# A change to a kernel

A Trainium2 kernel in raw Bass. Each change is traced through the code before it is run; then its result is given, and at the end why.

## The inputs

From the reference program:

~~~python
kernel_name = 'mk_recurrent_d2_jaxref_r8_3e0e69'
~~~

The reference program's inputs, by name, type and shape:

~~~text
L0_attn_x: float32 [8, 512, 128]
L0_attn_Wq: float32 [128, 128]
L0_attn_bq: float32 [128]
L0_attn_Wk: float32 [128, 128]
L0_attn_bk: float32 [128]
L0_attn_Wv: float32 [128, 128]
L0_attn_bv: float32 [128]
L0_attn_Wo: float32 [128, 128]
L0_attn_bo: float32 [128]
L0_ffn_ln_w: float32 [128]
L0_ffn_ln_b: float32 [128]
L0_ffn_router_w: float32 [128, 8]
L0_ffn_gate_w: float32 [8, 128, 256]
L0_ffn_up_w: float32 [8, 128, 256]
L0_ffn_down_w: float32 [8, 256, 128]
L0_ffn_sh_gate: float32 [128, 256]
L0_ffn_sh_up: float32 [128, 256]
L0_ffn_sh_down: float32 [256, 128]
L1_attn_W_in: float32 [128, 256]
L1_attn_conv_w: float32 [256, 1, 4]
L1_attn_conv_b: float32 [256]
L1_attn_W_x: float32 [256, 40]
L1_attn_W_dt: float32 [8, 256]
L1_attn_b_dt: float32 [256]
L1_attn_A_log: float32 [256, 16]
L1_attn_D: float32 [256]
L1_attn_W_out: float32 [256, 128]
L1_ffn_w_gate: int32 [384, 128]
L1_ffn_w_up: int32 [384, 128]
L1_ffn_w_down: int32 [128, 384]
~~~

## The kernel

This version passes the check below. Parts that the changes do not touch are left out, as marked.

~~~python
import concourse.bass as bass
from concourse import mybir
from contextlib import ExitStack
def attention_moe_mamba_ffn(nc, t, out):
    fp32 = mybir.dt.float32
    i32 = mybir.dt.int32
    u32 = mybir.dt.uint32
    ALU = mybir.AluOpType
    ACT = mybir.ActivationFunctionType
    X = mybir.AxisListType.X
    ds = bass.ds
    P = 128
    NB, L, D = t["x"].shape
    TPB = L // P
    NT = NB * TPB
    NE = t["router"].shape[1]
    I = t["gate"].shape[2]
    KI = I // P
    SLOT_TILES = NT + NE
    LN_EPS = 1e-5
    DI = t["W_in"].shape[1]
    KH = DI // P
    NS = t["A_log"].shape[1]
    TAPS = t["conv_w"].shape[1]
    RX = t["W_x"].shape[1]
    RDT = RX - 2 * NS
    HID = t["wg"].shape[1]
    KF = HID // P
    DEQUANT = 1.0 / 127.0
    A_LOG_MAX = 80.0
    ctx = ExitStack()
    with ctx:
        def sb(name, shape, dt=fp32):
            return ctx.enter_context(nc.sbuf_tensor(name, shape, dt))
        def sem(name):
            return ctx.enter_context(nc.semaphore(name))
        xs_dram = nc.dram_tensor("xs_dram", [SLOT_TILES * P, D], fp32, kind="Internal").ap()
        ys_dram = nc.dram_tensor("ys_dram", [SLOT_TILES * P, D], fp32, kind="Internal").ap()
        bt_dram = nc.dram_tensor("bt_dram", [NB, NS, L], fp32, kind="Internal").ap()
        x_all = sb("x_all", [P, NT, D])
        res_all = sb("res_all", [P, NT, D])
        xnT_all = sb("xnT_all", [P, NB * L])
        nfT_all = sb("nfT_all", [P, NB * L])
        nf_all = sb("nf_all", [P, NT, D])
        vo_all = sb("vo_all", [P, NT, D])
        attn_all = sb("attn_all", [P, NT, D])
# ... lines 47 to 55 stand in the diff
        b_dt = sb("b_dt", [P, KH])
        A = sb("A", [P, KH, NS])
        Dcol = sb("Dcol", [P, KH])
        W_out = sb("W_out", [P, KH, D])
        W_outD = sb("W_outD", [P, KH, D])
        wgu = sb("wgu", [P, 2 * HID])
        wd = sb("wd", [P, KF, D])
        wi = nf_all[:, :, :].rearrange("p j d -> p (j d)")[:, 0:3 * HID].bitcast(i32)
        xn1T_all = vo_all[:, :, :].rearrange("p j d -> p (j d)")
        layer0 = ctx.enter_context(ExitStack())
        def sb(name, shape, dt=fp32):
            return layer0.enter_context(nc.sbuf_tensor(name, shape, dt))
# ... lines 68 to 80 left out
        ident = const[:, 0:P]
        lower = const[:, P:2 * P]
        ones = const[:, 2 * P:3 * P]
# ... lines 84 to 86 left out
        bank = [psum[:, i, :] for i in range(8)]
        s_passed = sem("waits_passed")
        def alone(eng):
            eng.sem_inc(s_passed, 1)
        s_w = sem("weights_loaded")
# ... lines 92 to 102 stand in the diff
            link(nc.vector.tensor_tensor(mean, me, mo, ALU.add))
            link(nc.vector.tensor_scalar(mean, mean, 0.5, None, ALU.mult))
            link(nc.vector.tensor_tensor(tmp, me, mo, ALU.subtract))
            link(nc.vector.tensor_tensor(tmp, tmp, tmp, ALU.mult))
            link(nc.vector.tensor_tensor(var, st[:, :, 2], st[:, :, 5], ALU.add))
            link(nc.vector.tensor_scalar(var, var, 1.0 / D, None, ALU.mult))
            link(nc.vector.scalar_tensor_tensor(var, tmp, 0.25, var, ALU.mult, ALU.add))
        with ExitStack() as ph:
            def sb1(name, shape, dt=fp32):
                return ph.enter_context(nc.sbuf_tensor(name, shape, dt))
# ... lines 113 to 115 left out
            std = sb1("std", [P, 2, NT])
# ... lines 117 to 121 left out
            half = sb1("half", [P, NT])
            eq = sb1("eq", [P, NT, NE])
            first = sb1("first", [P, NT])
# ... lines 125 to 135 left out
            S = {n: sem("p1_" + n) for n in
# ... lines 137 to 158 left out
            block = ph.enter_context(nc.Block())
            @block.sync
            def _(sp):
                for b in range(NB):
                    sp.dma_start(x_all[:, b * TPB:(b + 1) * TPB, :],
                                 t["x"][b].rearrange("(j p) d -> p j d", p=P)).then_inc(s_x[b], 16)
                sp.wait_ge(s_w, 16 * 12)
                for dst, src in [(WqT[:, :], t["WqT"]), (WkT[:, :], t["WkT"]),
                                 (shgu[:, 0:I], t["sh_gate"]), (shgu[:, I:2 * I], t["sh_up"]),
                                 (shdown[:, :, :], t["sh_down"].rearrange("(k p) h -> p k h", p=P)),
                                 (gud[:, :, 0:I], t["gate"].rearrange("e h i -> h e i")),
                                 (gud[:, :, I:2 * I], t["up"].rearrange("e h i -> h e i")),
                                 (gud[:, :, 2 * I:2 * I + D], t["down"][:, 0:P, :].rearrange("e p h -> p e h")),
                                 (gud[:, :, 2 * I + D:WE], t["down"][:, P:2 * P, :].rearrange("e p h -> p e h"))]:
                    sp.dma_start(dst, src).then_inc(s_we, 16)
                sp.wait_ge(s_zero, 1)
                z4 = xs_dram.rearrange("(a p r) d -> a p (r d)", a=4, p=P)
                for a in range(4):
                    sp.dma_start(z4[a], zeros[:, :]).then_inc(s_zd, 16)
                sp.wait_ge(s_zd, 64)
            @block.gpsimd
            def _(pool):
                nc.gpsimd.memset(eps[:, :], LN_EPS).then_inc(s_eps, 1)
                nc.gpsimd.memset(bvb[:, :], 1.0).then_inc(s_ones, 1)
                nc.gpsimd.memset(zeros[:, :], 0.0).then_inc(s_zero, 1)
                nc.gpsimd.memset(W_dt[:, :], 0.0)
                pool.wait_ge(s_ones, 1)
                pool.wait_ge(s_w, 16 * 12)
                nc.gpsimd.tensor_scalar(bvb[:, :], bvb[:, :], cols[:, 4:5], None, ALU.mult).then_inc(s_bvb, 1)
            @block.tensor
            def _(pe):
# ... lines 190 to 245 left out
            def _(act):
# ... lines 247 to 261 left out
                def half_scores(b):
                    act.wait_ge(S["top"], b + 1)
                    nc.scalar.activation(half[:, b * TPB:(b + 1) * TPB], top[:, b * TPB:(b + 1) * TPB], ACT.Tanh,
                                         scale=0.5).then_inc(S["half"], 1)
                def scaled(b):
                    act.wait_ge(S["score"], b + 1)
                    act.wait_ge(S["nf_ps"], b + 1)
                    for i in tiles(b):
                        ins = nc.scalar.activation(nf_all[:, i, :], bank[bN[b % 2]][:, cols4(i)], ACT.Copy,
                                                   scale=score[:, i:i + 1])
# ... lines 272 to 292 left out
            def _(dve):
                n = [0]
                def link(ins):
                    n[0] += 1
                    ins.then_inc(s_dve, 1)
                    dve.wait_ge(s_dve, n[0])
                def norms(b):
                    dve.wait_ge(s_rs, 1)
                    for i in tiles(b):
                        ins = nc.vector.tensor_scalar(res_all[:, i, :], x_all[:, i, :], mean_r[:, i:i + 1],
                                                      rstd1[:, i:i + 1], ALU.subtract, ALU.mult)
                    ins.then_inc(S["xn"], 1)
# ... lines 305 to 400 left out
        with ExitStack() as ph:
            def sb3(name, shape, dt=fp32):
                return ph.enter_context(nc.sbuf_tensor(name, shape, dt))
# ... lines 404 to 421 left out
            S = {n: sem("p3_" + n) for n in names}
            s_sc = sem("p3_scattered")
            s_cr = sem("p3_credits_given")
            def at(b, n, c):
                return (b + 1) * names[n] + c
            UN = 4
            over = xnT_all[:, :]
            xs_t = over[:, 0:UN * D].rearrange("p (u d) -> p u d", d=D)
            xT = over[:, 512:512 + 2 * P].rearrange("p (u s) -> p u s", s=P)
            th = over[:, 768:768 + 2 * I].rearrange("p (u i) -> p u i", i=I)
            ha = over[:, 1280:1280 + I]
            hm = over[:, 1536:1536 + 2 * I].rearrange("p (u i) -> p u i", i=I)
            hT = over[:, 2048:2048 + 2 * KI * P].rearrange("p (u k s) -> p u k s", k=KI, s=P)
            yt = over[:, 2560:2560 + UN * D].rearrange("p (u d) -> p u d", d=D)
# ... lines 436 to 441 stand in the diff
            block = ph.enter_context(nc.Block())
            @block.sync
# ... lines 444 to 450 stand in the diff
                                     (A[:, :, :], t["A_log"].rearrange(kh, p=P)),
                                     (Dcol[:, :], t["D"].rearrange("(h p) -> p h", p=P)),
                                     (W_out[:, :, :], t["W_out"].rearrange(kh, p=P)),
                                     (W_dt[0:RDT, :], t["W_dt"])]:
                        sp.dma_start(dst, src).then_inc(s_lw, 16)
                sp.wait_ge(S["k_ps"], at(NB - 1, "k_ps", 1))
# ... lines 457 to 462 stand in the diff
                    sp.dma_start(dst, src).then_inc(s_lw, 16)
                for u in range(SLOT_TILES):
                    if u + UN < SLOT_TILES:
                        sp.wait_ge(E["xT_ps"], u + 1)
                        sp.dma_start(xs_t[:, u % UN, :], slots(xs_dram, u + UN)).then_inc(s_in[u % UN], 16)
                    sp.wait_ge(E["y"], u + 1)
                    sp.dma_start(slots(ys_dram, u), yt[:, u % UN, :]).then_inc(s_out[u % UN], 16)
                for u in range(UN):
                    sp.wait_ge(s_out[u], 16 * (SLOT_TILES // UN))
            @block.gpsimd
            def _(pool):
                for n, per in names.items():
                    pool.sem_inc(S[n], per)
                for i in range(NT):
                    pool.indirect_dma_start(xs_dram, bass.IndirectOffsetOnAxis(ap=pos[:, i:i + 1], axis=0),
                                            nf_all[:, i, :], None).then_inc(s_sc, 16)
                    if i % TPB == TPB - 1:
                        pool.wait_ge(s_sc, (i + 1) * 16)
            @block.tensor
            def _(pe):
# ... lines 483 to 504 left out
                def round_(b, more):
                    def w(n, c):
                        pe.wait_ge(S[n], at(b, n, c))
                    def turn(j):
                        w("p", j + 1)
                        w("pT_sb", j + 1 - 2)
                        for c in range(TPB):
                            ins = nc.tensor.transpose(bank[2 + j % 2][:, c * P:(c + 1) * P],
                                                      PR[:, j % 2, c * P:(c + 1) * P], ident)
                        ins.then_inc(S["pT_ps"], 1)
# ... lines 515 to 565 left out
                    nc.tensor.transpose(bank[u % 2][:, 0:P], xs_t[:, u % UN, :], ident).then_inc(E["xT_ps"], 1)
# ... lines 567 to 620 left out
            def _(act):
# ... lines 622 to 635 left out
                def round_(b, more):
                    def w(n, c):
                        act.wait_ge(S[n], at(b, n, c))
                    def probs(j):
# ... lines 640 to 643 left out
                        nc.scalar.activation(PR[:, j % 2, :], W[:, j % 2, :], ACT.Exp, bias=nbias[:, j:j + 1],
                                             scale=0.1, accum_out=rsum[:, j:j + 1]).then_inc(S["p"], 1)
                    def turned(j):
                        w("pT_ps", j + 1)
                        w("o_ps", j + 1 - 2)
                        nc.scalar.activation(PT[:, j % 2, :, :], bank[2 + j % 2].rearrange("p (c s) -> p c s", s=P),
                                             ACT.Copy).then_inc(S["pT_sb"], 1)
# ... lines 651 to 676 left out
                def x_out(u):
                    act.wait_ge(E["xT_ps"], u + 1)
                    if u >= 2:
                        act.wait_ge(E["gu_ps"], u - 1)
                    nc.scalar.activation(xT[:, u % 2, :], bank[u % 2][:, 0:P], ACT.Copy).then_inc(E["xT"], 1)
# ... lines 682 to 687 left out
                def y_out(u):
                    act.wait_ge(E["y_ps"], u + 1)
                    if u >= UN:
                        act.wait_ge(s_out[u % UN], 16 * (u // UN))
                    nc.scalar.activation(yt[:, u % UN, :], bank[6 + u % 2][:, 0:D], ACT.Copy).then_inc(E["y"], 1)
# ... lines 693 to 698 stand in the diff
                    if u:
                        y_out(u - 1)
                y_out(SLOT_TILES - 1)
            @block.vector
            def _(dve):
                def attended(b):
                    dve.wait_ge(S["rinv"], at(b, "rinv", 1))
                    dve.wait_ge(S["o_ps"], at(b, "o_ps", TPB))
                    nc.vector.tensor_tensor(attn_all[:, ds(b * TPB, TPB), :],
                                            bank[4].rearrange("p (j d) -> p j d", d=D),
                                            rinv[:, :, None].to_broadcast([P, TPB, D]), ALU.mult).then_inc(S["attn"], 1)
                def inverse(b):
                    dve.wait_ge(S["p"], at(b, "p", TPB))
                    dve.wait_ge(S["attn"], at(b, "attn", 0))
                    nc.vector.reciprocal(rinv[:, :], rsum[:, :]).then_inc(S["rinv"], 1)
                def queries(b):
                    dve.wait_ge(S["q_ps"], at(b, "q_ps", 1))
                    dve.wait_ge(S["s_ps"], at(b, "s_ps", 0))
                    nc.vector.tensor_scalar(q_w[:, :], bank[5], cols[:, 0:1], None, ALU.add).then_inc(S["q_sb"], 1)
                def round_(b, first, more):
                    def w(n, c):
                        dve.wait_ge(S[n], at(b, n, c))
                    def theta(j):
# ... lines 722 to 729 left out
                        nc.vector.scalar_tensor_tensor(W[:, j % 2, :], T1[:, j % 2, :], 1.5, U[:, :],
                                                       ALU.mult, ALU.add).then_inc(S["w"], 1)
# ... lines 732 to 747 left out
                    def residual():
                        w("shd_ps", 1)
                        nc.vector.tensor_tensor(res_all[:, ds(b * TPB, TPB), :], res_all[:, ds(b * TPB, TPB), :],
                                                bank[7].rearrange("p (j d) -> p j d", d=D), ALU.add).then_inc(S["res"], 1)
# ... lines 752 to 771 left out
                def hidden(u):
# ... lines 773 to 775 left out
                    nc.vector.scalar_tensor_tensor(ha[:, :], th[:, u % 2, :], 1.0, bank[2 + u % 2][:, 0:I],
                                                   ALU.add, ALU.mult).then_inc(E["ha"], 1)
# ... lines 778 to 782 left out
                def h_out(u):
                    dve.wait_ge(E["hT_ps"], u + 1)
                    if u >= 2:
                        dve.wait_ge(E["y_ps"], u - 1)
# ... lines 787 to 959 stand in the diff
                return ph.enter_context(nc.sbuf_tensor(name, shape, dt))
            NP = NS // 2
            R = 4
            RA = 2
            ON_ACT = (5, 7, 9, 15)
            ON_DVE = tuple(n for n in range(NS) if n not in ON_ACT)
# ... lines 966 to 972 stand in the diff
            dbx = nfT_all[:, :].rearrange("p (r n l) -> p r n l", n=2, l=L)
            dA = psum[:, 0:2 * RA, :].rearrange("p (r n) l -> p r n l", n=2)
            tc_ = sb6("tconv", [P, KH, L])
            xv = sb6("xv", [P, KH, L])
# ... lines 977 to 987 left out
            delta = sb6("delta", [P, 2, KH, L])
            du = sb6("du", [P, 2, KH, L])
            acc = sb6("acc", [P, 2, TPB, D])
            skip_sb = sb6("skip_sb", [P, 2, TPB, D])
# ... lines 992 to 997 stand in the diff
            s_o = sem("p6_out_stored")
            names = {"xv_ps": KH, "yh": KH, "tc": KH, "xv": KH, "ff_ps": KF, "tf": KF, "fa": KF, "hf": KF,
                     "ssm_ps": 1, "ssm": 1, "C_ps": 1, "C": 1, "dn_ps": 1, "tg": 1, "G1": 1, "dt_ps": KH, "rl": KH,
                     "ey": 1, "lg": 1, "e1": 1, "corr": 1, "sp": 1, "delta": 1, "du": 1, "acc_ps": 1, "acc0": 1, "t": 1,
                     "ts": len(ON_ACT), "accP": len(ON_ACT),
                     "dA": 2 * NP, "dbx": 2 * NP, "scan": 2 * NP, "G": NS, "acc": len(ON_DVE) * TPB, "os": 1, "og": 1, "ow": 1}
            S = {n: sem("p6_" + n) for n in names}
            def at(b, n, c):
                return (b + 2) * names[n] + c
            bM, Gb = (4, 5), (6, 7)
# ... lines 1008 to 1024 left out
            block = ph.enter_context(nc.Block())
            @block.sync
            def _(sp):
                def round_(b, p, scan, prep, ahead, end):
                    if prep:
                        sp.wait_ge(S["ssm"], at(b + 1, "ssm", 1))
                        alone(sp)
                        sp.dma_start(bt_dram[ds(b + 1, 1)].rearrange("a n l -> (a n) l"), ssmT[RDT:RDT + NS, :])\
                            .then_inc(s_bst, 16)
                    if end:
                        sp.wait_ge(S["ow"], at(b - 1, "ow", 1))
                        alone(sp)
                        sp.dma_start(out[ds(b - 1, 1)].rearrange("a (j p) d -> p (a j) d", p=P), ow[:, :, :])\
                            .then_inc(s_o, 16)
                    if prep:
# ... lines 1040 to 1045 stand in the diff
                                .then_inc(s_bld[q], 16)
                rounds(sp, round_)
                sp.wait_ge(s_o, 16 * (NB + 1))
            @block.gpsimd
            def _(pool):
                for n, per in names.items():
# ... lines 1052 to 1057 stand in the diff
                    def sum_scaled(c, i):
                        pool.wait_ge(S["ts"], at(c, "ts", i + 1))
                        pool.wait_ge(S["accP"], at(c, "accP", i if i > 1 else 0))
                        if i == 1:
                            pool.wait_ge(S["og"], at(c - 1, "og", 1))
                        nc.gpsimd.tensor_tensor(accP[:, :, :], ts[:, 0, :, :] if i == 1 else accP[:, :, :],
                                                ts[:, i, :, :], ALU.add).then_inc(S["accP"], 2 if i == 1 else 1)
# ... lines 1065 to 1078 left out
                    def softplus_high():
# ... lines 1080 to 1083 left out
                        nc.gpsimd.tensor_tensor(lg[:, :, :], lg[:, :, :], rl[:, :, :], ALU.add).then_inc(S["sp"], 1)
# ... lines 1085 to 1137 left out
            def _(pe):
# ... lines 1139 to 1149 left out
                def round_(b, p, scan, prep, ahead, end):
# ... lines 1151 to 1193 left out
                    def ffn_down():
                        w("hf", KF)
                        for j in range(TPB):
                            for k in range(KF):
# ... lines 1198 to 1203 stand in the diff
                            project(2 * q - 1)
                        if prep:
                            if q == 0:
# ... lines 1207 to 1210 left out
                                dt(0)
                                dt(1)
                            elif q < 5:
# ... lines 1214 to 1224 stand in the diff
            @block.scalar
            def _(act):
                act.wait_ge(s_set, 1)
                def decays(b, p, q):
                    if q == 0:
                        act.wait_ge(S["delta"], at(b, "delta", 1))
                    for h in range(KH):
                        i = 2 * q + h
                        act.wait_ge(S["scan"], at(b, "scan", i + 1 - RA))
                        for k in range(2):
# ... lines 1235 to 1240 stand in the diff
                    nc.scalar.activation(tc_[:, h, :], bank[bM[h]], ACT.Tanh, bias=convb[:, h:h + 1])\
                        .then_inc(S["tc"], 1)
                    act.wait_ge(S["tc"], at(c, "tc", h + 1))
                    nc.scalar.activation(bank[bM[h]], bank[bM[h]], ACT.Identity, bias=convb[:, h:h + 1])\
                        .then_inc(S["yh"], 1)
                def scale_state(c, p, i):
# ... lines 1247 to 1250 left out
                    for j in range(TPB):
                        ins = nc.scalar.activation(ts[:, i, j, :], bank[Gb[n % 2]][:, j * P:(j + 1) * P], ACT.Copy,
                                                   scale=Cc[:, p, j, n:n + 1])
                    ins.then_inc(S["ts"], 1)
                def round_(b, p, scan, prep, ahead, end):
                    def w(n, c):
                        act.wait_ge(S[n], at(b + 1, n, c))
                    def ffn_tanh(k):
                        w("ff_ps", k + 1)
                        w("fa", k)
                        nc.scalar.activation(tf[:, :], bank[bM[0]], ACT.Tanh, scale=0.5).then_inc(S["tf"], 1)
                    def ssm_out():
# ... lines 1263 to 1265 left out
                        nc.scalar.activation(ssmT[0:RX, :], bank[bM[0]][0:RX, :], ACT.Copy).then_inc(S["ssm"], 1)
# ... lines 1267 to 1285 left out
                    def ln_one_plus():
                        w("ey", 1)
                        w("delta", 0)
                        nc.scalar.activation(lg[:, :, :], ab[:, :, :], ACT.Ln, bias=1.0).then_inc(S["lg"], 1)
                    def one_plus():
                        w("ey", 1)
                        w("delta", 0)
                        nc.scalar.activation(e1[:, :, :], ab[:, :, :], ACT.Identity, bias=1.0).then_inc(S["t"], 1)
                    def one_minus():
                        w("t", 1)
                        nc.scalar.activation(e1[:, :, :], e1[:, :, :], ACT.Identity, bias=1.0, scale=-1.0)\
                            .then_inc(S["e1"], 1)
# ... lines 1298 to 1303 left out
                    def gate_tanh():
                        w("dn_ps", 1)
                        w("G1", 0)
                        nc.scalar.activation(tg[:, :], bank[bM[1]], ACT.Tanh).then_inc(S["tg"], 1)
                    for q in range(NP):
# ... lines 1309 to 1317 left out
                            ssm_out()
                            skip_out()
                        elif q == 1:
# ... lines 1321 to 1344 stand in the diff
            @block.vector
# ... lines 1346 to 1351 stand in the diff
                    def ws(n, c):
                        dve.wait_ge(S[n], at(b, n, c))
                    def scans(q):
                        if not scan:
                            return
                        for h in range(KH):
# ... lines 1358 to 1361 left out
                            nc.vector.tensor_tensor_scan(hring[:, i % R, :, :].rearrange("p n l -> p (n l)"),
                                                         dA[:, i % RA, :, :].rearrange("p n l -> p (n l)"),
                                                         dbx[:, i % R, :, :].rearrange("p n l -> p (n l)"),
                                                         0.0, ALU.mult, ALU.add).then_inc(S["scan"], 1)
                    def add_state(b, p, m):
# ... lines 1367 to 1372 left out
                        for j in range(TPB):
                            if i:
                                dve.wait_ge(S["acc"], at(b, "acc", (i - 1) * TPB + j + 1))
                            nc.vector.scalar_tensor_tensor(acc[:, p, j, :], bank[Gb[m % 2]][:, j * P:(j + 1) * P],
                                                           Cc[:, p, j, m:m + 1],
                                                           acc[:, p, j, :] if i else skip_sb[:, p, j, :],
                                                           ALU.mult, ALU.add).then_inc(S["acc"], 1)
                    def conv_gate():
                        w("acc_ps", 0)
                        w("du", 0)
                        for h in range(KH):
                            w("yh", h + 1)
                            nc.vector.scalar_tensor_tensor(xv[:, h, :], tc_[:, h, :], 1.0, bank[bM[h]],
                                                           ALU.add, ALU.mult).then_inc(S["xv"], 1)
# ... lines 1387 to 1394 left out
                            .then_inc(S["hf"], 1)
                    def gate():
                        w("tg", 1)
# ... lines 1398 to 1407 stand in the diff
                            if end:
                                for m in (NS - 2, NS - 1):
                                    if m in ON_DVE:
                                        add_state(b - 1, 1 - p, m)
                        elif scan:
                            for m in (2 * q - 2, 2 * q - 1):
                                if m in ON_DVE:
# ... lines 1415 to 1420 stand in the diff
           "gate": "L0_ffn_gate_w", "up": "L0_ffn_up_w", "down": "L0_ffn_down_w", "sh_gate": "L0_ffn_sh_gate",
           "sh_up": "L0_ffn_sh_up", "sh_down": "L0_ffn_sh_down", "W_in": "L1_attn_W_in", "conv_b": "L1_attn_conv_b",
           "W_x": "L1_attn_W_x", "W_dt": "L1_attn_W_dt", "b_dt": "L1_attn_b_dt", "A_log": "L1_attn_A_log",
           "D": "L1_attn_D", "W_out": "L1_attn_W_out"}
_TRANSPOSED = {"WqT": "L0_attn_Wq", "WkT": "L0_attn_Wk", "WoT": "L0_attn_Wo", "wg": "L1_ffn_w_gate",
               "wu": "L1_ffn_w_up", "wd": "L1_ffn_w_down"}
def _shape_constants(tiles, experts):
    import numpy as np
    p = np.arange(128)
    over = np.ones((128, 1), np.float32)
# ... lines 1431 to 1450 left out
~~~

## The check

Each version is built for the chip and then run in the instruction-level simulator with its race detector on. The run must end, and the outputs must be finite and agree with the reference within bounds. A version can fail by a data race, a semaphore race, a deadlock, NaN or inf, wrong values, a read of memory that it has not written, or a refusal by the build. The simulator fills memory that was never written with NaN and refuses most reads of bytes that still belong to an earlier tile.

## Change 1, to the kernel above

~~~diff
--- before.py
+++ after.py
@@ -47,9 +47,9 @@
         const = sb("const", [P, t["const"].shape[1]])
         psum = ctx.enter_context(nc.psum_tensor("psum", [P, 8, 512], fp32))
         stats = sb("stats", [P, NT, 6])
+        pos = sb("pos", [P, NT], u32)
         W_in = sb("W_in", [P, DI])
         W_taps = sb("W_taps", [P, TAPS, DI])
-        convw = sb("convw", [P, KH, TAPS])
         convb = sb("convb", [P, KH])
         W_x = sb("W_x", [P, KH, RX])
         W_dt = sb("W_dt", [P, DI])
@@ -92,11 +92,12 @@
         s_we = sem("attention_and_expert_weights_loaded")
         s_lw = sem("layer1_weights_loaded")
         s_x = [sem(f"x_loaded_{i}") for i in range(NB)]
+        s_amin = sem("p4_A_bounded")
+        s_aexp = sem("p4_A_exp")
         mean_r = sb("mean_r", [P, NT])
         rstd1 = sb("rstd1", [P, NT])
         rstd12 = sb("rstd12", [P, NT])
         score = sb("score", [P, NT])
-        pos = sb("pos", [P, NT], u32)
         guoff = sb("guoff", [P, SLOT_TILES], i32)
         def mean_var(dve, link, mean, var, tmp, st):
             me, mo = st[:, :, 1], st[:, :, 4]
@@ -436,6 +437,7 @@
             E = {n: sem("p4_" + n) for n in ("xT_ps", "xT", "gu_ps", "th", "ha", "hm", "hT_ps", "hT", "y_ps", "y")}
             s_in = [sem(f"p4_slots_loaded_{i}") for i in range(UN)]
             s_out = [sem(f"p4_slots_stored_{i}") for i in range(UN)]
+            taps_b = nfT_all[:, 0:TAPS * DI]
             gud_flat = gud[:, :, :].rearrange("p e w -> p (e w)")
             def slots(dram, u):
                 return dram[u * P:(u + 1) * P, :]
@@ -444,7 +446,7 @@
             def _(sp):
                 kh = "(h p) a -> p h a"
                 with nc.allow_non_contiguous_dma("columns of small vectors"):
-                    for dst, src in [(W_in[:, :], t["W_in"]), (convw[:, :, :], t["conv_w"].rearrange(kh, p=P)),
+                    for dst, src in [(W_in[:, :], t["W_in"]),
                                      (convb[:, :], t["conv_b"].rearrange("(h p) -> p h", p=P)),
                                      (W_x[:, :, :], t["W_x"].rearrange(kh, p=P)),
                                      (b_dt[:, :], t["b_dt"].rearrange("(h p) -> p h", p=P)),
@@ -457,6 +459,9 @@
                 sp.wait_ge(s_sc, NT * 16)
                 for u in range(UN):
                     sp.dma_start(xs_t[:, u, :], slots(xs_dram, u)).then_inc(s_in[u], 16)
+                sp.wait_ge(S["shg_ps"], at(NB - 1, "shg_ps", KI))
+                sp.dma_start(taps_b, t["conv_w"].rearrange("c k -> (c k)").rearrange("(a n) -> a n", a=1)
+                             .to_broadcast([P, TAPS * DI])).then_inc(s_lw, 16)
                 for dst, src in [(wi[:, 0:HID], t["wg"]), (wi[:, HID:2 * HID], t["wu"]),
                                  (wi[:, 2 * HID:3 * HID].rearrange("p (k d) -> p k d", d=D),
                                   t["wd"].rearrange("(k p) d -> p k d", p=P))]:
@@ -693,6 +698,9 @@
                 x_out(0)
                 x_out(1)
                 for u in range(SLOT_TILES):
+                    if u == 16:
+                        act.wait_ge(s_amin, 1)
+                        nc.scalar.activation(A[:, :, :], A[:, :, :], ACT.Exp).then_inc(s_aexp, 1)
                     tanh(u)
                     if u + 2 < SLOT_TILES:
                         x_out(u + 2)
@@ -787,173 +795,33 @@
                     nc.vector.tensor_copy(hT[:, u % 2, :, :],
                                           bank[4 + u % 2][:, 0:KI * P].rearrange("p (k s) -> p k s", s=P))\
                         .then_inc(E["hT"], 1)
+                def layer1_weights(k):
+                    if k == 0:
+                        dve.wait_ge(s_lw, 16 * 12)
+                        nc.vector.tensor_scalar(A[:, :, :], A[:, :, :], A_LOG_MAX, None, ALU.min).then_inc(s_amin, 1)
+                        nc.vector.tensor_scalar(convb[:, :], convb[:, :], 0.5, None, ALU.mult)
+                    elif k < 5:
+                        d = k - 1
+                        nc.vector.scalar_tensor_tensor(W_taps[:, d, :],
+                                                       taps_b.rearrange("p (c k) -> p k c", k=TAPS)[:, d, :], 0.5,
+                                                       W_in[:, :], ALU.mult, ALU.mult)
+                    elif k < 7:
+                        h = k - 5
+                        nc.vector.tensor_scalar(W_outD[:, h, :], W_out[:, h, :], Dcol[:, h:h + 1], None, ALU.mult)
+                    elif k < 10:
+                        m = slice((k - 7) * 2 * P, (k - 6) * 2 * P)
+                        nc.vector.tensor_scalar(wgu[:, m], wi[:, m], DEQUANT, None, ALU.mult)
+                    elif k == 10:
+                        nc.vector.tensor_scalar(wd[:, :, :].rearrange("p k d -> p (k d)"), wi[:, 2 * HID:3 * HID],
+                                                0.5 * DEQUANT, None, ALU.mult)
+                    elif k == 11:
+                        dve.wait_ge(s_aexp, 1)
+                        nc.vector.tensor_scalar(A[:, :, :], A[:, :, :], -1.0, None, ALU.mult)
                 for u in range(SLOT_TILES):
                     hidden(u)
                     h_out(u)
-        with ExitStack() as ph:
-            def sb5(name, shape, dt=fp32):
-                return ph.enter_context(nc.sbuf_tensor(name, shape, dt))
-            NQ = 2 * TPB
-            moe_w = sb5("moe_w", [P, 2, TPB, D])
-            pos_w = sb5("pos_w5", [P, 2, TPB], u32)
-            gp = sb5("gp", [P, 2, TPB * D])
-            gt = sb5("gt", [P, 2, TPB * D])
-            gg = sb5("gg", [P, TPB * D])
-            sg = sb5("sg", [P, TPB * D])
-            st_w = sb5("st_w", [P, NQ, 6])
-            mean1 = sb5("mean1", [P, NQ])
-            var1 = sb5("var1", [P, NQ])
-            tmp1 = sb5("tmp1", [P, NQ])
-            std1 = sb5("std1", [P, NQ])
-            rs1 = sb5("rs1", [P, NQ])
-            xn1 = sb5("xn1", [P, 2, TPB, D])
-            tapdiag = sb5("tapdiag", [P, KH, TAPS, P])
-            s_diag = sem("p5_tap_diagonals")
-            s_taps = sem("p5_taps_ps")
-            s_pw = [sem(f"p5_pos_ready_{i}") for i in range(2)]
-            s_moe = [sem(f"p5_gathered_{i}") for i in range(2)]
-            s_amin = sem("p5_A_bounded")
-            s_aexp = sem("p5_A_exp")
-            names = {n: 2 for n in ("gp", "gt", "gg", "sg", "x1", "xn", "xT_ps", "xT")}
-            names |= {"bn": 1, "mv": 7, "var": 1, "std": 1, "rs": 1}
-            S = {n: sem("p5_" + n) for n in names}
-            def at(r, n, c):
-                return (r + 1) * names[n] + c
-            block = ph.enter_context(nc.Block())
-            @block.gpsimd
-            def _(pool):
-                for n, per in names.items():
-                    pool.sem_inc(S[n], per)
-                with pool.Fori(0, NB // 2) as r:
-                    for i in range(2):
-                        pool.wait_ge(S["gp"], at(r, "gp", i + 1 - 2))
-                        nc.gpsimd.tensor_copy(pos_w[:, i, :], pos[:, ds((r * 2 + i) * TPB, TPB)]).then_inc(s_pw[i], 1)
-                        pool.wait_ge(s_pw[i], r + 1)
-                        alone(pool)
-                        for j in range(TPB):
-                            pool.indirect_dma_start(
-                                moe_w[:, i, j, :], None, ys_dram,
-                                bass.IndirectOffsetOnAxis(ap=pos_w[:, i, j:j + 1], axis=0)).then_inc(s_moe[i], 16)
-            @block.tensor
-            def _(pe):
-                pe.wait_ge(s_diag, 1)
-                for h in range(KH):
-                    for k in range(TAPS):
-                        ins = nc.tensor.matmul(bank[2 + h][:, k * P:(k + 1) * P], ones, tapdiag[:, h, k, :],
-                                               start=True, stop=True)
-                ins.then_inc(s_taps, 1)
-                with pe.Fori(0, NB // 2) as r:
-                    for i in range(2):
-                        pe.wait_ge(S["xn"], at(r, "xn", i + 1))
-                        pe.wait_ge(S["xT"], at(r, "xT", i + 1 - 2))
-                        for j in range(TPB):
-                            ins = nc.tensor.transpose(bank[i][:, j * P:(j + 1) * P], xn1[:, i, j, :], ident)
-                        ins.then_inc(S["xT_ps"], 1)
-            @block.scalar
-            def _(act):
-                act.wait_ge(s_amin, 1)
-                nc.scalar.activation(A[:, :, :], A[:, :, :], ACT.Exp).then_inc(s_aexp, 1)
-                def turned(r, i):
-                    act.wait_ge(S["xT_ps"], at(r, "xT_ps", i + 1))
-                    nc.scalar.activation(xn1T_all[:, ds((r * 2 + i) * L, L)], bank[i], ACT.Copy).then_inc(S["xT"], 1)
-                def round_(r, first):
-                    for i in range(2):
-                        act.wait_ge(S["gp"], at(r, "gp", i + 1))
-                        act.wait_ge(S["gg"], at(r, "gg", i + 1 - 2))
-                        nc.scalar.activation(gt[:, i, :], gp[:, i, :], ACT.Tanh, scale=0.5).then_inc(S["gt"], 1)
-                    if not first:
-                        for i in range(2):
-                            turned(r - 1, i)
-                    act.wait_ge(S["var"], at(r, "var", 1))
-                    act.wait_ge(S["rs"], at(r, "rs", 0))
-                    nc.scalar.activation(std1[:, :], var1[:, :], ACT.Sqrt).then_inc(S["std"], 1)
-                round_(0, True)
-                with act.Fori(1, NB // 2) as r:
-                    round_(r, False)
-                for i in range(2):
-                    turned(NB // 2 - 1, i)
-            @block.vector
-            def _(dve):
-                dve.wait_ge(s_lw, 16 * 12)
-                nc.vector.tensor_scalar(A[:, :, :], A[:, :, :], A_LOG_MAX, None, ALU.min).then_inc(s_amin, 1)
-                for h in range(KH):
-                    for k in range(TAPS):
-                        ins = nc.vector.tensor_scalar(tapdiag[:, h, k, :], ident, convw[:, h, k:k + 1], 0.5,
-                                                      ALU.mult, ALU.mult)
-                ins.then_inc(s_diag, 1)
-                nc.vector.tensor_scalar(convb[:, :], convb[:, :], 0.5, None, ALU.mult)
-                for h in range(KH):
-                    nc.vector.tensor_scalar(W_outD[:, h, :], W_out[:, h, :], Dcol[:, h:h + 1], None, ALU.mult)
-                nc.vector.tensor_scalar(wgu[:, :], wi[:, 0:2 * HID], DEQUANT, None, ALU.mult)
-                nc.vector.tensor_scalar(wd[:, :, :].rearrange("p k d -> p (k d)"), wi[:, 2 * HID:3 * HID],
-                                        0.5 * DEQUANT, None, ALU.mult)
-                dve.wait_ge(s_aexp, 1)
-                nc.vector.tensor_scalar(A[:, :, :], A[:, :, :], -1.0, None, ALU.mult)
-                def tok(a):
-                    return a.rearrange("p (j d) -> p j d", d=D)
-                def rng(a, r, i):
-                    return a[:, ds((r * 2 + i) * TPB, TPB), :]
-                def gate_in(r, i):
-                    dve.wait_ge(s_moe[i], (r + 1) * 16 * TPB)
-                    dve.wait_ge(S["gg"], at(r, "gg", i + 1 - 2))
-                    nc.vector.tensor_tensor(tok(gp[:, i, :]), rng(res_all, r, i), moe_w[:, i, :, :], ALU.add)\
-                        .then_inc(S["gp"], 1)
-                def norm(r):
-                    dve.wait_ge(S["std"], at(r, "std", 1))
-                    nc.vector.reciprocal(rs1[:, :], std1[:, :]).then_inc(S["rs"], 1)
-                    dve.wait_ge(S["rs"], at(r, "rs", 1))
-                    for i in range(2):
-                        dve.wait_ge(S["xT_ps"], at(r, "xT_ps", i + 1 - 2))
-                        for j in range(TPB):
-                            c = i * TPB + j
-                            ins = nc.vector.tensor_scalar(xn1[:, i, j, :], x_all[:, ds(r * NQ + c, 1), :],
-                                                          mean1[:, c:c + 1], rs1[:, c:c + 1], ALU.subtract, ALU.mult)
-                        ins.then_inc(S["xn"], 1)
-                def residual(r, i):
-                    dve.wait_ge(S["gt"], at(r, "gt", i + 1))
-                    dve.wait_ge(S["sg"], at(r, "sg", i))
-                    nc.vector.scalar_tensor_tensor(gg[:, :], gt[:, i, :], 1.0, gp[:, i, :], ALU.add, ALU.mult)\
-                        .then_inc(S["gg"], 1)
-                    dve.wait_ge(S["gg"], at(r, "gg", i + 1))
-                    dve.wait_ge(S["x1"], at(r, "x1", i))
-                    nc.vector.scalar_tensor_tensor(tok(sg[:, :]), tok(gg[:, :]), 0.5, rng(attn_all, r, i),
-                                                   ALU.mult, ALU.mult).then_inc(S["sg"], 1)
-                    dve.wait_ge(S["sg"], at(r, "sg", i + 1))
-                    nc.vector.tensor_tensor(rng(x_all, r, i), rng(x_all, r, i), tok(sg[:, :]), ALU.add)\
-                        .then_inc(S["x1"], 1)
-                def moments(r):
-                    dve.wait_ge(S["x1"], at(r, "x1", 2))
-                    dve.wait_ge(S["var"], at(r, "var", 0))
-                    for c in range(NQ):
-                        ins = nc.vector.bn_stats(st_w[:, c:c + 1, :], x_all[:, ds(r * NQ + c, 1), :])
-                    ins.then_inc(S["bn"], 1)
-                    dve.wait_ge(S["bn"], at(r, "bn", 1))
-                    dve.wait_ge(S["xn"], at(r, "xn", 0))
-                    dve.wait_ge(S["std"], at(r, "std", 0))
-                    n = [0]
-                    def link(ins):
-                        n[0] += 1
-                        ins.then_inc(S["mv"], 1)
-                        dve.wait_ge(S["mv"], at(r, "mv", n[0]))
-                    mean_var(dve, link, mean1[:, :], var1[:, :], tmp1[:, :], st_w)
-                    nc.vector.tensor_scalar(var1[:, :], var1[:, :], LN_EPS, None, ALU.add).then_inc(S["var"], 1)
-                def round_(r, first):
-                    gate_in(r, 0)
-                    if not first:
-                        norm(r - 1)
-                    residual(r, 0)
-                    gate_in(r, 1)
-                    residual(r, 1)
-                    moments(r)
-                round_(0, True)
-                dve.wait_ge(s_taps, 1)
-                for h in range(KH):
-                    nc.vector.tensor_tensor(W_taps[:, :, h * P:(h + 1) * P],
-                                            W_in[:, None, h * P:(h + 1) * P].to_broadcast([P, TAPS, P]),
-                                            bank[2 + h].rearrange("p (k d) -> p k d", d=P), ALU.mult)
-                with dve.Fori(1, NB // 2) as r:
-                    round_(r, False)
-                norm(NB // 2 - 1)
+                    if u >= 12 and u % 2 == 0:
+                        layer1_weights((u - 12) // 2)
         layer0.close()
         with ExitStack() as ph:
             def sb6(name, shape, dt=fp32):
@@ -966,7 +834,7 @@
             Bbc = attn_all[:, :, :].rearrange("p j d -> p (j d)").rearrange("p (n l) -> p n l", l=L)
             Bbc2 = nf_all[:, :, :].rearrange("p j d -> p (j d)").rearrange("p (n l) -> p n l", l=L)
             def B_pair(q):
-                half = Bbc if q < NP // 2 else Bbc2
+                half = Bbc2 if q < NP // 2 else Bbc
                 m = (2 * q) % (NS // 2)
                 return half[:, m:m + 2, :]
             hring = xnT_all[:, :].rearrange("p (r n l) -> p r n l", n=2, l=L)
@@ -992,6 +860,18 @@
             ts = sb6("ts", [P, len(ON_ACT), TPB, D])
             accP = sb6("accP", [P, TPB, D])
             ow = sb6("ow", [P, TPB, D])
+            GROUPS = ((0,), (1, 2, 3), (4, 5, 6, 7))
+            mean1 = sb6("mean1", [P, NT])
+            var1 = sb6("var1", [P, NT])
+            tmp1 = sb6("tmp1", [P, NT])
+            std1 = sb6("std1", [P, NT])
+            rs1 = sb6("rs1", [P, NT])
+            over = xnT_all[:, :]
+            g_w = over[:, 0:2 * L].rearrange("p (r l) -> p r l", l=L)
+            sg = over[:, 2 * L:4 * L].rearrange("p (r l) -> p r l", l=L)
+            xn1 = over[:, 4 * L:8 * L].rearrange("p (r j d) -> p r j d", j=TPB, d=D)
+            F = {n: sem("p5_" + n) for n in ("si", "sg", "x1", "bn", "mv", "var", "std", "rs", "xn", "xT_ps", "xT")}
+            s_moe = [sem(f"p5_gathered_{i}") for i in range(2)]
             s_set = sem("p6_zeros_set")
             s_bst = sem("p6_B_stored")
             s_bld = [sem(f"p6_B_loaded_{q}") for q in range(NP)]
@@ -1040,6 +920,8 @@
                         sp.wait_ge(s_bst, (b + 3) * 16)
                         alone(sp)
                         for q in range(NP):
+                            if not scan and q == NP // 2:
+                                sp.wait_ge(F["sg"], NB)
                             sp.wait_ge(S["dbx"], at(b, "dbx", 2 * q + 2))
                             alone(sp)
                             sp.dma_start(B_pair(q), bt_dram[ds(b + 1, 1), 2 * q:2 * q + 2, :].to_broadcast([P, 2, L]))\
@@ -1052,6 +934,13 @@
                     pool.sem_inc(S[n], 2 * per)
                 pool.sem_inc(s_bst, 16)
                 pool.sem_inc(s_o, 16)
+                for b in range(NB):
+                    if b >= 2:
+                        pool.wait_ge(s_moe[b % 2], 16 * TPB * (b // 2))
+                    for i in range(b * TPB, (b + 1) * TPB):
+                        pool.indirect_dma_start(res_all[:, i, :], None, ys_dram,
+                                                bass.IndirectOffsetOnAxis(ap=pos[:, i:i + 1], axis=0),
+                                                compute_op=ALU.add).then_inc(s_moe[b % 2], 16)
                 def round_(b, p, scan, prep, ahead, end):
                     def w(n, c):
                         pool.wait_ge(S[n], at(b + 1, n, c))
@@ -1198,6 +1087,8 @@
                                 ins = mm(bank[bM[1]][:, j * P:(j + 1) * P], hff[:, k, j * P:(j + 1) * P], wd[:, k, :],
                                          k == 0, k == KF - 1)
                         ins.then_inc(S["dn_ps"], 1)
+                    if scan and prep and not end:
+                        pe.wait_ge(F["xT"], NB)
                     for q in range(NP):
                         if q:
                             project(2 * q - 2)
@@ -1214,11 +1105,30 @@
                                 ffn_up(q - 2)
                             elif q == 5:
                                 ffn_down()
+                        if prep and not scan:
+                            if q == 2:
+                                turn(1)
+                            elif q == 3:
+                                turn(2)
+                                turn(3)
+                                pe.wait_ge(F["xT"], 2)
+                            elif q == 7:
+                                for i in GROUPS[2]:
+                                    turn(i)
                         if q >= 6 and ahead:
                             x_in(b + 2, q - 6)
                     project(NS - 2)
                     project(NS - 1)
+                def turn(i):
+                    pe.wait_ge(F["xn"], i + 1)
+                    if i >= 2:
+                        pe.wait_ge(F["xT"], i - 1)
+                    for j in range(TPB):
+                        ins = nc.tensor.transpose(bank[Gb[i % 2]][:, j * P:(j + 1) * P], xn1[:, i % 4, j, :], ident)
+                    ins.then_inc(F["xT_ps"], 1)
                 pe.wait_ge(s_set, 1)
+                turn(0)
+                pe.wait_ge(F["xT"], 1)
                 x_in(0, 0)
                 x_in(0, 1)
                 rounds(pe, round_)
@@ -1235,6 +1145,19 @@
                             ins = nc.scalar.activation(dA[:, i % RA, k, 1:L], delta[:, p, h, 1:L], ACT.Exp,
                                                        scale=A[:, h, 2 * q + k:2 * q + k + 1])
                         ins.then_inc(S["dA"], 1)
+                def gates(i):
+                    act.wait_ge(s_moe[i % 2], 16 * TPB * (i // 2 + 1))
+                    if i >= 2:
+                        act.wait_ge(F["sg"], i - 1)
+                    nc.scalar.activation(g_w[:, i % 2, :], res_all[:, i * TPB:(i + 1) * TPB, :]
+                                         .rearrange("p j d -> p (j d)"), ACT.Silu).then_inc(F["si"], 1)
+                def roots(g):
+                    act.wait_ge(F["var"], g + 1)
+                    c = slice(GROUPS[g][0] * TPB, (GROUPS[g][-1] + 1) * TPB)
+                    nc.scalar.activation(std1[:, c], var1[:, c], ACT.Sqrt).then_inc(F["std"], 1)
+                def turned(i):
+                    act.wait_ge(F["xT_ps"], i + 1)
+                    nc.scalar.activation(xn1T_all[:, i * L:(i + 1) * L], bank[Gb[i % 2]], ACT.Copy).then_inc(F["xT"], 1)
                 def conv_silu(c, h):
                     act.wait_ge(S["xv_ps"], at(c, "xv_ps", h + 1))
                     act.wait_ge(S["xv"], at(c, "xv", h + 1 - KH))
@@ -1321,24 +1244,53 @@
                             C_out()
                             abs_relu(0)
                             abs_relu(1)
+                            if not scan:
+                                roots(1)
                             exp_neg()
+                            if not scan:
+                                ln_one_plus()
+                                one_plus()
+                                one_minus()
+                                gates(4)
+                                turned(1)
                         elif q == 2:
                             ffn_tanh(0)
-                            ln_one_plus()
+                            if scan:
+                                ln_one_plus()
+                            else:
+                                gates(5)
                         elif q == 3:
                             ffn_tanh(1)
-                            one_plus()
-                            one_minus()
+                            if scan:
+                                one_plus()
+                                one_minus()
+                            else:
+                                turned(2)
+                                turned(3)
+                                gates(6)
                         elif q == 4:
                             ffn_tanh(2)
+                            if not scan:
+                                gates(7)
                         elif q == 5:
                             gate_tanh()
                         elif q == 6 and ahead:
                             conv_silu(b + 2, 0)
+                            if not scan:
+                                roots(2)
                         elif q == 7:
                             decays(b + 1, 1 - p, 0)
                             if ahead:
                                 conv_silu(b + 2, 1)
+                            if not scan:
+                                for i in GROUPS[2]:
+                                    turned(i)
+                gates(0)
+                roots(0)
+                gates(1)
+                turned(0)
+                gates(2)
+                gates(3)
                 conv_silu(0, 0)
                 conv_silu(0, 1)
                 rounds(act, round_)
@@ -1346,6 +1298,44 @@
             def _(dve):
                 nc.vector.memset(ssmT[:, :], 0.0)
                 nc.vector.memset(dA[:, :, :, 0:1], 0.0).then_inc(s_set, 1)
+                def rows_of(a, i):
+                    return a[:, i * TPB:(i + 1) * TPB, :].rearrange("p j d -> p (j d)")
+                def residual(i):
+                    dve.wait_ge(F["si"], i + 1)
+                    if i >= 2:
+                        dve.wait_ge(F["x1"], i - 1)
+                    nc.vector.tensor_tensor(sg[:, i % 2, :], g_w[:, i % 2, :], rows_of(attn_all, i), ALU.mult)\
+                        .then_inc(F["sg"], 1)
+                    dve.wait_ge(F["sg"], i + 1)
+                    nc.vector.tensor_tensor(rows_of(x_all, i), rows_of(x_all, i), sg[:, i % 2, :], ALU.add)\
+                        .then_inc(F["x1"], 1)
+                    dve.wait_ge(F["x1"], i + 1)
+                    for j in range(i * TPB, (i + 1) * TPB):
+                        ins = nc.vector.bn_stats(stats[:, j, :], x_all[:, j, :])
+                    ins.then_inc(F["bn"], 1)
+                linked = [0]
+                def link(ins):
+                    linked[0] += 1
+                    ins.then_inc(F["mv"], 1)
+                    dve.wait_ge(F["mv"], linked[0])
+                def moments(g):
+                    c = slice(GROUPS[g][0] * TPB, (GROUPS[g][-1] + 1) * TPB)
+                    dve.wait_ge(F["bn"], GROUPS[g][-1] + 1)
+                    mean_var(dve, link, mean1[:, c], var1[:, c], tmp1[:, c], stats[:, c, :])
+                    nc.vector.tensor_scalar(var1[:, c], var1[:, c], LN_EPS, None, ALU.add).then_inc(F["var"], 1)
+                def norms(g):
+                    c = slice(GROUPS[g][0] * TPB, (GROUPS[g][-1] + 1) * TPB)
+                    dve.wait_ge(F["std"], g + 1)
+                    nc.vector.reciprocal(rs1[:, c], std1[:, c]).then_inc(F["rs"], 1)
+                    dve.wait_ge(F["rs"], g + 1)
+                    for i in GROUPS[g]:
+                        if i >= 4:
+                            dve.wait_ge(F["xT_ps"], i - 3)
+                        for j in range(TPB):
+                            k = i * TPB + j
+                            ins = nc.vector.tensor_scalar(xn1[:, i % 4, j, :], x_all[:, k, :], mean1[:, k:k + 1],
+                                                          rs1[:, k:k + 1], ALU.subtract, ALU.mult)
+                        ins.then_inc(F["xn"], 1)
                 def round_(b, p, scan, prep, ahead, end):
                     def w(n, c):
                         dve.wait_ge(S[n], at(b + 1, n, c))
@@ -1398,10 +1388,22 @@
                         dve.wait_ge(S["og"], at(b, "og", 0))
                         nc.vector.scalar_tensor_tensor(G1[:, 1 - p, :], tg[:, :], 1.0, bank[bM[1]], ALU.add, ALU.mult)\
                             .then_inc(S["G1"], 1)
+                    if scan and prep and not end:
+                        dve.wait_ge(F["xT_ps"], NB)
                     for q in range(NP):
                         scans(q)
                         if prep and 3 <= q < 6:
                             ffn_hidden(q - 3)
+                        if prep and not scan:
+                            if q == 1:
+                                norms(1)
+                                residual(4)
+                            elif 2 <= q < 5:
+                                residual(q + 3)
+                            elif q == 5:
+                                moments(2)
+                            elif q == 7:
+                                norms(2)
                         if q == 0:
                             if prep:
                                 conv_gate()
@@ -1415,6 +1417,13 @@
                                     add_state(b, p, m)
                         if prep and q == 6:
                             gate()
+                residual(0)
+                moments(0)
+                norms(0)
+                residual(1)
+                residual(2)
+                residual(3)
+                moments(1)
                 rounds(dve, round_)
 _RENAME = {"x": "L0_attn_x", "Wv": "L0_attn_Wv", "bq": "L0_attn_bq", "bk": "L0_attn_bk", "bv": "L0_attn_bv",
            "bo": "L0_attn_bo", "ln_w": "L0_ffn_ln_w", "ln_b": "L0_ffn_ln_b", "router": "L0_ffn_router_w",
~~~

### Trace

**Step 1. The diff in order.**
- Persistent tiles: `pos` moves out of `layer0`; `convw` goes; `s_amin`, `s_aexp` become global.
- Phase 4: `taps_b` is `nfT_all[:, 0:TAPS*DI]`, filled by a broadcast DMA on `s_lw`; ACT does the `A` exponential at u = 16; DVE does `layer1_weights(k)` at even u from 12.
- Phase 5 is removed, with its banks 0 to 3, `moe_w`, `tapdiag` and register loop.
- Phase 6: `B_pair` swaps halves; `g_w`, `sg`, `xn1` alias `xnT_all`; semaphores `F` and `s_moe` are new; SP waits `F["sg"]`; Pool gathers with add into `res_all`.
- PE gains `turn` in banks 6 and 7; ACT gains `gates`, `roots`, `turned`; DVE gains `residual`, `moments`, `norms`.

**Step 2. Does `s_lw` still reach 16*12?** The list without `convw` has 8 entries (W_in, convb, W_x, b_dt, A, Dcol, W_out, W_dt). The taps add 1 and `wi` adds 3, so 12. SP issues all of them before its slot loop, so the DVE wait at u = 12 does not depend on later SP work.

**Step 3. Are the weights the same?** `taps_b` holds conv_w in (c k) order; the view `p k c` at `d` gives conv_w[:, d], times 0.5, times `W_in`. The old path made the same product through `tapdiag` and `ones`. `A` goes min (u = 12, `s_amin`), Exp (ACT u = 16, `s_aexp`), then negation (k = 11, u = 34). SLOT_TILES is NT + NE, with NT = 32 (`GROUPS` fixes NB = 8, and TPB = 4), so u = 34 exists for NE of 3 or more. `taps_b` is overwritten only after the wait for the last `shg_ps`; the other readers of `nfT_all` stand in lines left out.

**Step 4. Gathers.** Pool waits `s_moe[b % 2] >= 64*(b//2)` before batch b >= 2, so two batches never share an unfinished count. ACT waits `64*(i//2+1)`: all four DMAs of its batch. Accumulating DMA belongs to GpSimd according to the Trainium skill's DMA page, and the destination rows are disjoint. `pos` now outlives `layer0.close()`. This closes.

**Step 5. Ring reuse.** `gates(i)` waits `F["sg"] >= i-1`, so `g_w` slot i%2 has been read by residual i-2. `residual(i)` waits `F["x1"] >= i-1` before rewriting `sg`. `norms` for i >= 4 waits `F["xT_ps"] >= i-3`. Scans write `hring` over these bytes only after DVE waits `F["xT_ps"], NB` in the first scanning round. `attn_all` receives B data only after SP waits `F["sg"], NB`.

**Step 6. Prologue, run by hand.** ACT `gates(0)` gives si 1. DVE `residual(0)`, `moments(0)` give var 1. ACT `roots(0)` gives std 1. DVE `norms(0)` gives xn 1. PE `turn(0)` gives xT_ps 1. ACT `gates(1)`, `turned(0)` give xT 1, and PE passes `pe.wait_ge(F["xT"], 1)` into `x_in(0, 0)`, `x_in(0, 1)`. `gates(2)` and `gates(3)` need sg 1 and 2. No cycle here.

**Step 7. Round b = -1 (prep without scan), q = 1 to 4.** ACT q = 1: `roots(1)` needs var 2, set before the rounds. `gates(4)` needs sg 3. `turned(1)` needs xT_ps 2, from PE q = 2 `turn(1)`, which needs xn 2 from DVE q = 1 `norms(1)`. DVE then does `residual(4)` after `gates(4)`, which stands before `turned(1)` on ACT. Could `turn(3)` block? It needs xT 2, supplied by `turned(1)`. ACT q = 3 does `turned(2)`, `turned(3)`, then `gates(6)`; DVE takes `ffn_hidden(0)` before `residual(6)`, so `ffn_tanh(1)` can be fed. At q = 4, `gates(7)` needs sg 6, given by `residual(5)`. After this xT is 4 and all eight gates are issued.

**Step 8. q = 5 and 6.** DVE `moments(2)` needs bn 8 and gives var 3. PE issues `x_in(1, 0)` at q = 6. ACT does `conv_silu(1, 0)`, then `roots(2)`, giving std 3. This also proceeds.

**Step 9. q = 7 across PE and ACT.** Can the new transposes finish before the remaining convolution? PE runs, in this order:
`for i in GROUPS[2]: turn(i)` and only then `x_in(b + 2, q - 6)`, that is `x_in(1, 1)`.
`turn(i)` contains `pe.wait_ge(F["xT"], i - 1)`. With xT at 4: `turn(4)` needs 3 and passes; `turn(5)` needs 4 and passes; `turn(6)` needs 5, which only `turned(4)` can give.

ACT runs, in this order: `decays(b + 1, 1 - p, 0)`; `if ahead: conv_silu(b + 2, 1)`; then `turned(4)` to `turned(7)`.
`conv_silu(1, 1)` begins `act.wait_ge(S["xv_ps"], at(c, "xv_ps", h + 1))`. With KH = 2, `at(1, "xv_ps", 2)` is 3*2 + 2 = 8. The initial value is 2*KH = 4; `x_in(0, 0)` and `x_in(0, 1)` bring 6; `x_in(1, 0)` brings 7. The eighth comes only from `x_in(1, 1)`.

So PE waits at `turn(6)` for `turned(4)`; ACT stands before `turned(4)` waiting for `x_in(1, 1)`; PE has that instruction behind `turn(6)`.

**Step 10. Does anything break the cycle?** Is `ahead` true here? Only batch 0 is projected before `rounds`, so batch 1 must be projected in round -1 for round 0 to prepare it; `ahead` must hold. Is there another `turned(4)`? The printed calls are `turned(0)` in the prologue, 1 at q = 1, 2 and 3 at q = 3, and the group at q = 7. Each engine issues its own waits in program order, and the Trainium skill lets PE reorder only weight loads, not a projection past a blocked transpose. Two banks hold only two unevacuated transposes, so four in a row need ACT midway. The cycle holds on every schedule.

**Step 11. Remaining places.** `Silu` replaces the tanh form: (tanh(g/2)+1)*g*0.5 equals silu(g), so the value agrees. The skill lists `Silu` as an ACTIVATE function. Banks 6 and 7 in prep work of round -1 depend partly on lines left out.

**Step 12. Forecast.** No certain earlier fault appears. At q = 7 of the first round PE and ACT wait on each other: `turn(6)` needs F["xT"] 5, while `conv_silu(1, 1)` needs `xv_ps` 8. The run should hang there whatever the timing.

Verdict before the run: it deadlocks (chance of passing: 5 in 100).

### Result

The version deadlocked.

~~~text
DeadlockException: Deadlock detected!
simulate(): machine quiescent with 15 timeline(s) still parked — deadlock:
  Core 0: ACT waits for PE, PE waits for ACT.
  The program has branches, so an instruction said to be still to come may never run.
  Core 0: ACT is stuck at I-6778 (EventSemaphore, just before kernel.py:1164): p6_xv_ps (Sem209) is 7 and must be >= 8. PE I-5259 (Matmult, kernel.py:1029) would add 1, but comes 12 instructions after I-5245, where PE is stuck; 8 more instructions would add to it.
  Core 0: PE is stuck at I-5245 (Matmult, kernel.py:1127): p5_xT (Sem195) is 4 and must be >= 5. ACT I-6783 (Activation, kernel.py:1160) would add 1, but comes 3 instructions after I-6778, where ACT is stuck; 3 more instructions would add to it.
  Core 0: SP is stuck at I-4108 (EventSemaphore, just before kernel.py:912): p6_ssm (Sem218) is 3 and must be >= 4. ACT I-6799 (Activation, kernel.py:
~~~

## Trying a fix

Step 9 found it: p6_xv_ps is 7 where `conv_silu(1, 1)` needs 8, while p5_xT is 4 where PE's `turn(6)` needs 5. ACT can issue `turned(4)` to `turned(7)` before that convolution wait. ACT already got past `decays`, so only these two groups need exchanging.

~~~diff
--- before.py
+++ after.py
@@ -1281,9 +1281,9 @@
                         elif q == 7:
                             decays(b + 1, 1 - p, 0)
-                            if ahead:
-                                conv_silu(b + 2, 1)
                             if not scan:
                                 for i in GROUPS[2]:
                                     turned(i)
+                            if ahead:
+                                conv_silu(b + 2, 1)
                 gates(0)
                 roots(0)
~~~

`turn(4)` and `turn(5)` pass with xT at 4, `turned(4)` and `turned(5)` release `turn(6)` and `turn(7)`, and PE then reaches `x_in(1, 1)` for the later `conv_silu`. Counts and space stay the same. Transposes use banks 6 and 7, the convolution bank 5. The remaining risk is a race or a wrong value in the scanning rounds, which the hang kept from running and which rest partly on left-out lines. Chance of passing: 86 in 100.

The patched version passed the check.

The run confirms that this exchange on ACT removes the cycle and that the scanning rounds then pass the race and value checks; it was not run on a chip. The patch cures the fault. It takes no usable order from ACT: PE issues `x_in(1, 1)` behind `turn(7)`, so `conv_silu(1, 1)` could never have run before `turned(4)`. The transposes stay inside the first round. No other printed handoff shows the slip: at q = 3, `turn(3)` needs only `turned(1)`, issued at q = 1.

## Why change 1 failed

The deciding rule comes from the code's waits and the Trainium skill's overview: each engine has its own instruction stream, so a wait holds back everything behind it on that engine. Before the change, phase 5 turned its tiles in a block of its own, with no convolution between the transposes and their copies. A chip would hang as well (not run); the skill's page on hangs lists unsatisfiable semaphore waits as a cause.

The trace in hindsight. The forecast was right, and step 9 decided it. Recounted against the code: 8 + 1 + 3 = 12 transfers counted on `s_lw`, and u = 12 + 2 * 11 = 34 for the last weight step.

Two links rested on left-out lines: that `x_in` adds one to `xv_ps`, and that `ahead` is true in that round, which step 10 argued. The message bears both out, since it names the PE Matmult that would add 1 and shows ACT at the wait. The doubt about banks 6 and 7 in step 11 gets no answer from the deadlock itself, but the patched version kept those banks and passed.

To carry over. When a change interleaves new handoffs between engines into an existing pipeline, write the instructions of the engines concerned for the same trip side by side and check that their waits form no cycle, in which each engine needs something that another issues only behind its own blocked wait. Here four turns over two banks needed ACT midway.
